# Attention phase: Vector-engine steps for the row-maximum and output chains spread across the score-maximum units, with `nmp_ready` folded into `max_chain`

A Trainium2 kernel in raw Bass, reviewed for correctness before it was run.

## The reference

~~~python
import numpy as np
import jax
import jax.numpy as jnp
def _softmax(x, axis=-1):
    return jax.nn.softmax(x, axis=axis)
def _gelu(x):
    return jax.nn.gelu(x, approximate=True)
def _silu(x):
    return jax.nn.silu(x)
def _sigmoid(x):
    return jax.nn.sigmoid(x)
def _layernorm(x, axis=-1, eps=1e-05):
    m = jnp.mean(x, axis=axis, keepdims=True)
    v = jnp.var(x, axis=axis, keepdims=True)
    return (x - m) / jnp.sqrt(v + eps)
def _scatter_add(tgt, idx, src, axis=0):
    return tgt.at[idx].add(src)
def _segment_sum(src, seg, n):
    return jax.ops.segment_sum(src, seg, n)
kernel_name = 'mk_prb_d1_jaxref_r4_5b9f2b'
def setup_inputs(seed: int=0):
    np.random.seed(seed)
    _w = jnp.asarray
    def _L0_attn_setup():
        import jax, jax.numpy as jnp
        import numpy as np
        HIDDEN = 256
        HEADS = 16
        HEAD_DIM = HIDDEN // HEADS
        SCALE = HEAD_DIM ** (-0.5)
        key = jax.random.key(seed)
        ks = jax.random.split(key, 9)
        init = 1.0 / np.sqrt(HIDDEN)
        hidden_states = jax.random.normal(ks[0], (8, 256, HIDDEN), dtype=jnp.float32)
        def lin(k):
            kw, kb = jax.random.split(k)
            W = jax.random.uniform(kw, (HIDDEN, HIDDEN), jnp.float32, -init, init)
            b = jax.random.uniform(kb, (HIDDEN,), jnp.float32, -init, init)
            return (W, b)
        Wq, bq = lin(ks[1])
        Wk, bk = lin(ks[2])
        Wv, bv = lin(ks[3])
        Wo, bo = lin(ks[4])
        return {'hidden_states': hidden_states, 'Wq': Wq, 'bq': bq, 'Wk': Wk, 'bk': bk, 'Wv': Wv, 'bv': bv, 'Wo': Wo, 'bo': bo}
    _L0_attn_in = _L0_attn_setup()
    def _L0_ffn_setup():
        import jax, jax.numpy as jnp
        import numpy as np
        import math
        GOLDEN_CENTER = 1.0 / math.e
        GOLDEN_LOWER = 0.5 - math.log(4.0 / 3.0)
        GOLDEN_UPPER = 0.5
        B, T, D = (4, 512, 256)
        E = 8
        I = 1024 // (E // 2)
        def _routing_weights(x, Wr, temperature):
            inh = jax.nn.sigmoid(x @ Wr / temperature)
            in_zone = (inh >= GOLDEN_LOWER) & (inh <= GOLDEN_UPPER)
            dist = jnp.abs(inh - GOLDEN_CENTER)
            w = jnp.exp(-dist / 0.1) * in_zone.astype(x.dtype)
            wsum = w.sum(axis=-1, keepdims=True)
            no_expert = wsum < 1e-08
            fb = jnp.exp(-dist / 0.3)
            _, top2 = jax.lax.top_k(fb, 2)
            fb_mask = jax.nn.one_hot(top2, E, dtype=x.dtype).sum(axis=-2)
            fb_w = fb * fb_mask
            fb_w = fb_w / jnp.clip(fb_w.sum(axis=-1, keepdims=True), 1e-08)
            w = jnp.where(no_expert, fb_w, w)
            wsum = w.sum(axis=-1, keepdims=True)
            return w / jnp.clip(wsum, 1e-08)
        key = jax.random.key(seed)
        k = jax.random.split(key, 6)
        s_d = 1.0 / math.sqrt(D)
        s_i = 1.0 / math.sqrt(I)
        return {'x': jax.random.normal(k[0], (B, T, D), jnp.float32), 'Wg': jax.random.normal(k[1], (E, D, I), jnp.float32) * s_d, 'Wu': jax.random.normal(k[2], (E, D, I), jnp.float32) * s_d, 'Wd': jax.random.normal(k[3], (E, I, D), jnp.float32) * s_i, 'Wr': jax.random.normal(k[4], (D, E), jnp.float32) * s_d, 'temperature': jnp.ones((1,), jnp.float32)}
    _L0_ffn_in = _L0_ffn_setup()
    _d = {'L0_attn_hidden_states': _L0_attn_in['hidden_states'], 'L0_attn_Wq': _L0_attn_in['Wq'], 'L0_attn_bq': _L0_attn_in['bq'], 'L0_attn_Wk': _L0_attn_in['Wk'], 'L0_attn_bk': _L0_attn_in['bk'], 'L0_attn_Wv': _L0_attn_in['Wv'], 'L0_attn_bv': _L0_attn_in['bv'], 'L0_attn_Wo': _L0_attn_in['Wo'], 'L0_attn_bo': _L0_attn_in['bo'], 'L0_ffn_Wg': _L0_ffn_in['Wg'], 'L0_ffn_Wu': _L0_ffn_in['Wu'], 'L0_ffn_Wd': _L0_ffn_in['Wd'], 'L0_ffn_Wr': _L0_ffn_in['Wr'], 'L0_ffn_temperature': _L0_ffn_in['temperature']}
    _x0 = _d['L0_attn_hidden_states']
    _d['L0_attn_hidden_states'] = jax.random.normal(jax.random.fold_in(jax.random.key(seed), 1), (2, 4096, 256), dtype=_x0.dtype)
    del _x0
    return _d
def reference(L0_attn_hidden_states, L0_attn_Wq, L0_attn_bq, L0_attn_Wk, L0_attn_bk, L0_attn_Wv, L0_attn_bv, L0_attn_Wo, L0_attn_bo, L0_ffn_Wg, L0_ffn_Wu, L0_ffn_Wd, L0_ffn_Wr, L0_ffn_temperature):
    def _L0_attn_ref(hidden_states, Wq, bq, Wk, bk, Wv, bv, Wo, bo):
        import jax, jax.numpy as jnp
        import numpy as np
        HIDDEN = 256
        HEADS = 16
        HEAD_DIM = HIDDEN // HEADS
        SCALE = HEAD_DIM ** (-0.5)
        b, s, d = hidden_states.shape
        q = (hidden_states @ Wq.T + bq).reshape(b, s, HEADS, HEAD_DIM)
        k = (hidden_states @ Wk.T + bk).reshape(b, s, HEADS, HEAD_DIM)
        v = (hidden_states @ Wv.T + bv).reshape(b, s, HEADS, HEAD_DIM)
        q = q * SCALE
        scores = jnp.einsum('bqhd,bkhd->bhqk', q, k)
        probs = jax.nn.softmax(scores.astype(jnp.float32), axis=-1).astype(scores.dtype)
        out = jnp.einsum('bhqk,bkhd->bqhd', probs, v).reshape(b, s, d)
        return out @ Wo.T + bo
    def _L0_ffn_ref(x, Wg, Wu, Wd, Wr, temperature):
        import jax, jax.numpy as jnp
        import numpy as np
        import math
        GOLDEN_CENTER = 1.0 / math.e
        GOLDEN_LOWER = 0.5 - math.log(4.0 / 3.0)
        GOLDEN_UPPER = 0.5
        B, T, D = (4, 512, 256)
        E = 8
        I = 1024 // (E // 2)
        def _routing_weights(x, Wr, temperature):
            inh = jax.nn.sigmoid(x @ Wr / temperature)
            in_zone = (inh >= GOLDEN_LOWER) & (inh <= GOLDEN_UPPER)
            dist = jnp.abs(inh - GOLDEN_CENTER)
            w = jnp.exp(-dist / 0.1) * in_zone.astype(x.dtype)
            wsum = w.sum(axis=-1, keepdims=True)
            no_expert = wsum < 1e-08
            fb = jnp.exp(-dist / 0.3)
            _, top2 = jax.lax.top_k(fb, 2)
            fb_mask = jax.nn.one_hot(top2, E, dtype=x.dtype).sum(axis=-2)
            fb_w = fb * fb_mask
            fb_w = fb_w / jnp.clip(fb_w.sum(axis=-1, keepdims=True), 1e-08)
            w = jnp.where(no_expert, fb_w, w)
            wsum = w.sum(axis=-1, keepdims=True)
            return w / jnp.clip(wsum, 1e-08)
        weights = _routing_weights(x, Wr, temperature)
        gate = jnp.einsum('btd,edi->beti', x, Wg)
        up = jnp.einsum('btd,edi->beti', x, Wu)
        h = jax.nn.silu(gate) * up
        e_out = jnp.einsum('beti,eid->betd', h, Wd)
        out = jnp.einsum('bte,betd->btd', weights, e_out)
        return out
    x = L0_attn_hidden_states
    xn = _layernorm(x, axis=-1)
    x = x + _L0_attn_ref(xn, L0_attn_Wq, L0_attn_bq, L0_attn_Wk, L0_attn_bk, L0_attn_Wv, L0_attn_bv, L0_attn_Wo, L0_attn_bo) + _L0_ffn_ref(xn, L0_ffn_Wg, L0_ffn_Wu, L0_ffn_Wd, L0_ffn_Wr, L0_ffn_temperature)
    return x
_drawn_inputs = setup_inputs
def setup_inputs(seed=0):
    import zlib
    import numpy as np
    out = dict(_drawn_inputs(seed))
    spreads = {}
    factors = {'L0_attn_Wq': 8.0,
     'L0_attn_bq': 8.0,
     'L0_attn_Wk': 8.0,
     'L0_attn_bk': 64.0,
     'L0_attn_Wv': 6.714,
     'L0_attn_bv': 2.761,
     'L0_attn_bo': 3.59}
    for name, (base, spread) in spreads.items():
        noise = np.random.default_rng([zlib.crc32(name.encode()), seed]).standard_normal(out[name].shape)
        drawn = base * np.exp(spread * noise) if base else spread * noise
        out[name] = jnp.asarray(drawn.astype(out[name].dtype))
    for name, factor in factors.items():
        out[name] = (out[name] * factor).astype(out[name].dtype)
    return out
~~~

## The kernel before

This version passed the check below.

Parts that the change does not touch are left out, as marked.

~~~python
import concourse.bass as bass
from concourse import mybir
from contextlib import ExitStack
F32 = mybir.dt.float32
BF16 = mybir.dt.bfloat16
F32R = mybir.dt.float32r
ALU = mybir.AluOpType
ACT = mybir.ActivationFunctionType
AX = mybir.AxisListType
P = 128
B, S, D = 2, 4096, 256
H, HD = 16, 16
E, FI = 8, 256
TOK = B * S
KC = D // P
GT = 512
NG = TOK // GT
TPG = GT // P
NT = TOK // P
HEADS = B * H
QB = S // GT
KB = S // P
QUAD = 4
QUADS = KB // QUAD
MAXW = 1024
MAXU = S // MAXW
UNITS = TPG * MAXU
PAIRS = ((0, 0), (0, 1), (1, 0), (1, 1), (0, 2), (2, 0))
ROWS = len(PAIRS) * HD
ROWSM = ROWS + 2
VC = 32
PRING = 2 * QUAD
SCALE = HD ** -0.5
EPS = 1e-5
CENTER, LOWER, UPPER = 0.36787944117144233, 0.5 - 0.28768207245178085, 0.5
TINY = 1e-8
DMA = 16
def tools(nc, ctx):
    def sb(name, shape, dt):
        return ctx.enter_context(nc.sbuf_tensor(name, shape, dt))
    def pb(name, shape, dt):
        return ctx.enter_context(nc.psum_tensor(name, shape, dt))
    def sem(name):
        return ctx.enter_context(nc.semaphore(name))
    return sb, pb, sem
def wait_alone(engine, sem, value, passed):
    engine.wait_ge(sem, value)
    engine.sem_inc(passed, 1)
def product(nc, out, lhs, rhs, low_low=False):
# ... lines 50 to 54 left out
def setup_phase(nc, a, c):
    with ExitStack() as ctx:
# ... lines 57 to 77 left out
        def _(sp):
            for n, name in enumerate(("Wq", "Wk", "Wv", "Wo")):
                sp.dma_start(wnat[:, n, :, :], a[name].rearrange("(c p) i -> p c i", p=P)).then_inc(s_w, DMA)
            sp.dma_start(bq[:, :], a["bq"].rearrange("(c p) -> p c", p=P), allow_slow_non_contiguous=True).then_inc(s_small, DMA)
            sp.dma_start(c.bk[:, :], a["bk"].rearrange("(c p) -> p c", p=P), allow_slow_non_contiguous=True).then_inc(s_small, DMA)
            sp.dma_start(c.bv[:, :], a["bv"].partition_broadcast(P)).then_inc(s_small, DMA)
            sp.dma_start(c.bo[:, :], a["bo"].partition_broadcast(P)).then_inc(s_small, DMA)
# ... lines 85 to 87 left out
        def _(pool):
# ... lines 89 to 95 left out
            pool.wait_ge(s_ehigh, 3 * 2)
            nc.gpsimd.tensor_tensor(c.experts[1][:, 2, E - 2:, :, :], raw[2][:, E - 2:, :, :], c.experts[0][:, 2, E - 2:, :, :], ALU.subtract).then_inc(s_id, 1)
        @block.tensor
        def _(pe):
# ... lines 100 to 121 left out
        def _(dve):
            for n in range(3):
                for i in range(KC):
                    u = KC * n + i
                    dve.wait_ge(s_high, u + 1)
                    nc.vector.tensor_tensor(c.wT[n][1][:, i, :], psT[u % 2][:, 0:D], c.wT[n][0][:, i, :], ALU.subtract).then_inc(s_low, 1)
            for i in range(KC):
                u = KC * 3 + i
# ... lines 130 to 135 left out
            nc.vector.tensor_scalar(c.bqs[:, :], bq[:, :], SCALE, None, ALU.mult).then_inc(s_const, 1)
            nc.vector.reciprocal(c.rtemp[:, :], temp[:, :]).then_inc(s_const, 1)
            nc.vector.tensor_copy(c.wr[0][:, :, :], wr[:, :, :]).then_inc(s_const, 1)
            dve.wait_ge(s_const, 5)
            nc.vector.tensor_tensor(c.wr[1][:, :, :], wr[:, :, :], c.wr[0][:, :, :], ALU.subtract).then_inc(s_const, 1)
            for n in range(3):
                for half, e0 in enumerate((0, E // 2)):
                    e1 = E - 2 if n == 2 and e0 else e0 + E // 2
                    dve.wait_ge(s_ehigh, 2 * n + half + 1)
                    nc.vector.tensor_tensor(c.experts[1][:, n, e0:e1, :, :], raw[n][:, e0:e1, :, :], c.experts[0][:, n, e0:e1, :, :],
                                            ALU.subtract).then_inc(s_const, 1)
MISC = (("x", 0, "dve"), ("x", 1, "dve"), ("route", 0, "dve"), ("q", 0, "act"), ("q", 1, "act"),
        ("k", 0, "act"), ("k", 1, "act"), ("v", 0, "dve"), ("v", 1, "dve"))
MISC_AFTER = {1: (0, 1), 2: (2,), 3: (3, 4), 5: (5, 6), 7: (7, 8)}
MISC_ACT = sum(m[2] == "act" for m in MISC)
MISC_DVE = len(MISC) - MISC_ACT
SPLITS = 2 * KC
LINKS = 25
def emptied(n):
    return sum(m[2] == MISC[n][2] for m in MISC[:n + 1])
def token_phase(nc, a, c):
    with ExitStack() as ctx:
# ... lines 158 to 208 left out
        def rolled(engine, before, body):
            before()
            with engine.Fori(0, NG // 2 - 1) as gg:
                body(2 * gg, 0, False, True)
                body(2 * gg + 1, 1, False, True)
            body(NG - 2, 0, False, False)
            body(NG - 1, 1, True, False)
        def tokens_of(dram, g):
            return dram[bass.ds(g * GT, GT), :].rearrange("(t p) d -> p t d", p=P)
# ... lines 218 to 261 left out
        def _(pe):
            def misc_unit(g, par, n, first):
# ... lines 264 to 275 left out
                elif kind == "route":
                    pe.wait_ge(misc_dve, g * MISC_DVE + KC)
                    for t in range(TPG):
                        last = product(nc, bank[:, t * E:(t + 1) * E], tile_of(xT[par], t), pieces(c.wr), low_low=True)
                elif kind in "qk":
                    last = product(nc, bank[:, :], pieces(c.wT["qk".index(kind)], i * P, P), pieces(xT[par]))
# ... lines 282 to 302 left out
            def before():
                for n in range(len(MISC)):
                    misc_unit(0, 0, n, True)
            def body(g, par, last, more):
                for e in range(E):
# ... lines 308 to 362 left out
        def _(pool):
            def base_start(g, par):
                pool.wait_ge(x_loaded[par], (g // 2 + 1) * DMA)
                pool.wait_ge(base_stored[par], (g // 2 + 1) * DMA)
                for t in range(TPG):
                    ins = nc.gpsimd.tensor_tensor(base[par][:, t, :], x_in[par][:, t, :], c.bo[:, :], ALU.add)
                ins.then_inc(base_init, 1)
            def misc_unit(g, n):
                kind, i, _ = MISC[n]
                if kind in ("q", "k"):
# ... lines 373 to 376 left out
                    nc.gpsimd.tensor_tensor(part[u % 2][:, 2, :], rest[u % 2][:, :], part[u % 2][:, 1, :],
                                            ALU.subtract).then_inc(parts_ready, 1)
            def before():
                pool.sem_inc(parts_ready, 2)
# ... lines 381 to 384 left out
            def body(g, par, last, more):
                for e in range(E):
                    for half in range(KC):
                        pool.wait_ge(hh_ready, (g * E + e) * KC + half + 1)
                        nc.gpsimd.tensor_tensor(hid[e % 2][1][:, half, :], hraw[half][:, :], hid[e % 2][0][:, half, :],
                                                ALU.subtract).then_inc(hl_ready, 1)
                    if not last:
                        if e == 0:
# ... lines 393 to 397 left out
        def _(dve):
            def step(instruction, s, value):
                instruction.then_inc(s, 1)
                dve.wait_ge(s, value)
            def norm(g, par, first):
                dve.wait_ge(x_loaded[par], (g // 2 + 1) * DMA)
# ... lines 404 to 410 left out
                dve.wait_ge(std_done, g + 1)
                step(nc.vector.reciprocal(rstd[:, :], std[:, :]), vchain, g * LINKS + 2)
                if not first:
                    dve.wait_ge(misc_dve, (g - 1) * MISC_DVE + KC)
                for t in range(TPG):
                    ins = nc.vector.tensor_scalar(xn[:, t, :], x_in[par][:, t, :], mv[:, t, 0:1], rstd[:, t:t + 1],
                                                  ALU.subtract, ALU.mult)
                ins.then_inc(xn_done, 1)
            def route(g, par, n):
                count = [2]
                def link(instruction):
                    count[0] += 1
                    step(instruction, vchain, g * LINKS + count[0])
                z, ez, den, inh, off, dist, w, fb, zone, rank = (rt[:, i, :, :] for i in range(10))
                wsum, none, some, fsum, total, rtotal = (rs[:, i, :] for i in range(6))
# ... lines 426 to 431 left out
                dve.wait_ge(exp_given, g * 3 + 1)
                link(nc.vector.tensor_scalar(den, ez, 1.0, None, ALU.add))
                link(nc.vector.reciprocal(inh, den))
                link(nc.vector.tensor_scalar(off, inh, CENTER, None, ALU.subtract))
                nc.vector.scalar_tensor_tensor(out=dist, in0=off, scalar=-1.0, in1=off, op0=ALU.mult, op1=ALU.max).then_inc(dist_ready, 1)
                link(nc.vector.tensor_scalar(zone, inh, UPPER, None, ALU.is_le))
                link(nc.vector.scalar_tensor_tensor(out=zone, in0=inh, scalar=LOWER, in1=zone, op0=ALU.is_ge, op1=ALU.mult))
                dve.wait_ge(exp_given, g * 3 + 3)
                link(nc.vector.tensor_tensor(w, w, zone, ALU.mult))
                link(nc.vector.tensor_reduce(wsum, w, AX.X, ALU.add))
                link(nc.vector.tensor_scalar(none, wsum, TINY, None, ALU.is_lt))
                nc.vector.tensor_scalar(some, none, -1.0, 1.0, ALU.mult, ALU.add)
                for t in range(TPG):
                    mine = fb[:, t, :].unsqueeze(2).broadcast_to([P, E, E])
# ... lines 446 to 451 left out
                link(ins)
                link(nc.vector.tensor_tensor(beats[:, 0, :, :, :], beats[:, 0, :, :, :], beats[:, 1, :, :, :], ALU.max))
                link(nc.vector.tensor_reduce(rank, beats[:, 0, :, :, :], AX.X, ALU.add))
                link(nc.vector.scalar_tensor_tensor(out=fb, in0=rank, scalar=2.0, in1=fb, op0=ALU.is_lt, op1=ALU.mult))
                link(nc.vector.tensor_reduce(fsum, fb, AX.X, ALU.add))
                link(nc.vector.tensor_scalar(fsum, fsum, TINY, None, ALU.max))
                link(nc.vector.reciprocal(total, fsum))
                link(nc.vector.tensor_tensor(total, total, none, ALU.mult))
                nc.vector.tensor_tensor(w, w, over(some), ALU.mult)
                link(nc.vector.tensor_tensor(fb, fb, over(total), ALU.mult))
                link(nc.vector.tensor_tensor(w, w, fb, ALU.add))
                link(nc.vector.tensor_reduce(wsum, w, AX.X, ALU.add))
                link(nc.vector.tensor_scalar(rtotal, wsum, TINY, None, ALU.max))
                return w, rtotal, over, link, count
            def misc_unit(g, par, n):
                kind, i, _ = MISC[n]
                if kind == "x":
                    dve.wait_ge(xh_ready, g * KC + i + 1)
                    nc.vector.tensor_tensor(xT[par][1][:, i, :], misc[(par * len(MISC) + n) % 2][:, :], xT[par][0][:, i, :],
                                            ALU.subtract).then_inc(misc_dve, 1)
                elif kind == "route":
                    w, rtotal, over, link, count = route(g, par, n)
                    link(nc.vector.reciprocal(rs[:, 0, :], rtotal))
                    link(nc.vector.tensor_tensor(wts[par][:, :, :], w, over(rs[:, 0, :]), ALU.mult))
                    assert count[0] == LINKS, count
                elif kind in ("q", "k"):
                    u = (0 if kind == "q" else KC) + i
                    dve.wait_ge(misc_act, g * MISC_ACT + emptied(n))
                    dve.wait_ge(parts_ready, g * SPLITS + u + 1)
                    nc.vector.tensor_tensor(rest[u % 2][:, :], full[u % 2][:, :], part[u % 2][:, 0, :],
                                            ALU.subtract).then_inc(rest_ready, 1)
                elif kind == "v":
                    dve.wait_ge(misc_full, g * len(MISC) + n + 1)
                    bank = misc[(par * len(MISC) + n) % 2]
                    dve.wait_ge(v_stored[i], (g + 1) * DMA)
                    nc.vector.tensor_tensor(v_sb[i][:, :, :], bank[:, :].rearrange("p (t d) -> p t d", d=D),
                                            c.bv[:, :].unsqueeze(1).broadcast_to([P, 2, D]), ALU.add).then_inc(misc_dve, 1)
            def add_expert(g, par, e):
                idx = g * E + e
                dve.wait_ge(down_used, idx * 2 + 2)
                if e == 0:
                    dve.wait_ge(base_init, g + 1)
                for hf in range(2):
                    dve.wait_ge(down_full, idx * 2 + hf + 1)
                    for j in range(2):
                        t = 2 * hf + j
                        ins = nc.vector.scalar_tensor_tensor(out=base[par][:, t, :], in0=down[hf][:, j, :], scalar=wts[par][:, t, e:e + 1],
                                                             in1=base[par][:, t, :], op0=ALU.mult, op1=ALU.add)
                    ins.then_inc(down_used, 1)
            def before():
                dve.sem_inc(rest_ready, 2)
                dve.sem_inc(hid_ready, 2)
                dve.sem_inc(down_used, 2)
                norm(0, 0, True)
                for n in range(len(MISC)):
                    misc_unit(0, 0, n)
            def body(g, par, last, more):
                for e in range(E):
                    for half in range(KC):
                        dve.wait_ge(silu_done, (g * E + e) * KC + half + 1)
                        dve.wait_ge(hl_ready, (g * E + e) * KC + half + 1)
                        nc.vector.tensor_tensor(hraw[half][:, :], gated[half][:, :], up[half][:, :], ALU.mult).then_inc(hid_ready, 1)
                    if e:
                        add_expert(g, par, e - 1)
                    if not last:
                        if e == 0:
                            norm(g + 1, 1 - par, False)
                        for n in MISC_AFTER.get(e, ()):
                            misc_unit(g + 1, 1 - par, n)
                add_expert(g, par, E - 1)
            rolled(dve, before, body)
def attention_phase(nc, a, c):
    with ExitStack() as ctx:
        sb, pb, sem = tools(nc, ctx)
        RING = 2
        kr = sb("kr", [P, RING * S], BF16)
        qr = sb("qr", [P, RING * S], BF16)
        pr = sb("pr", [P, PRING, GT], F32)
        v_all = sb("v_all", [P, NT, D], F32)
        vst = [sb(f"vst{i}", [P, KB - QUAD, VC], F32) for i in range(2)]
        vtail = sb("vtail", [P, QUAD, VC], F32)
        oT = sb("oT", [P, GT], F32)
        mx = sb("mx", [P, TPG, MAXU], F32)
        nm = sb("nm", [P, TPG], F32)
        nmp = sb("nmp", [P, TPG, 2], BF16)
        osum = sb("osum", [P, TPG, HD + 1], F32)
        rden = sb("rden", [P, TPG], F32)
        sc = [pb(f"sc{i}", [P, MAXW], F32) for i in range(2)]
        st = [pb(f"st{i}", [P, GT], F32) for i in range(2)]
        pv = pb("pv", [P, GT], F32)
        post = pb("post", [P, GT], F32)
        loaded = sem("loaded")
        v_loaded = sem("v_loaded")
        v_cols = sem("v_columns_set")
        ones_set = sem("ones_set")
        sc_full = sem("sc_full")
        sc_read = sem("sc_read")
        nmp_ready = sem("nmp_ready")
        mt_full = sem("mt_full")
        m_rows = sem("m_rows")
        st_full = sem("st_full")
        exp_done = sem("exp_done")
        pv_done = sem("pv_done")
        pv_read = sem("pv_read")
        o_full = sem("o_full")
        o_read = sem("o_read")
        v_ready = sem("v_ready")
        vt_ready = sem("vt_ready")
        passed = sem("passed_a")
        max_chain, out_chain = sem("max_chain"), sem("out_chain")
        LOADS = 2 * len(PAIRS)
        LEAD = 2
        block = ctx.enter_context(nc.Block())
        def rolled(engine, slot):
            slot(0, 0, 0, False, True, True)
            with engine.Fori(1, QB) as qb:
                slot(0, qb, 0, True, True, True)
            with engine.Fori(0, HEADS // 2 - 1) as i:
                with engine.Fori(0, QB) as qb:
                    slot(2 * i + 1, qb, 1, True, True, True)
                with engine.Fori(0, QB) as qb:
                    slot(2 * i + 2, qb, 0, True, True, True)
            with engine.Fori(0, QB - LEAD) as qb:
                slot(HEADS - 1, qb, 1, True, True, True)
            slot(HEADS - 1, QB - 2, 1, True, True, False)
            slot(HEADS - 1, QB - 1, 1, True, False, False)
        def ring(stage):
            return (stage % RING) * S
        @block.sync
        def _(sp):
            def load(n):
                h, tok = n % H, (n // H) * S
                for w, dst in ((0, qr), (1, kr)):
                    for i, pair in enumerate(PAIRS):
                        sp.dma_start(dst[i * HD:(i + 1) * HD, bass.ds(ring(n), S)],
                                     c.parts_d[w, pair[w], bass.ds(h * HD, HD), bass.ds(tok, S)]).then_inc(loaded, DMA)
            load(0)
            sp.dma_start(v_all[:, :, :], c.v_d.rearrange("(t p) d -> p t d", p=P)).then_inc(v_loaded, DMA)
            sp.wait_ge(loaded, LOADS * DMA)
            load(1)
            with sp.Fori(RING, HEADS) as n:
                wait_alone(sp, loaded, n * LOADS * DMA, passed)
                wait_alone(sp, st_full, (n - RING + 1) * QB * KB, passed)
                load(n)
        @block.gpsimd
        def _(pool):
            def v_of(n, k0, k1):
                return v_all[:, bass.ds((n // H) * KB + k0, k1 - k0), bass.ds((n % H) * HD, HD)]
            def tail(n):
                nc.gpsimd.tensor_copy(vtail[:, :, 0:HD], v_of(n, KB - QUAD, KB)).then_inc(vt_ready, 1)
            def main(n, par):
                nc.gpsimd.tensor_copy(vst[par][:, :, 0:HD], v_of(n, 0, KB - QUAD)).then_inc(v_ready, 1)
            for v in (vst[0], vst[1], vtail):
                nc.gpsimd.memset(v[:, :, HD:HD + 1], 1.0).then_inc(v_cols, 1)
                nc.gpsimd.memset(v[:, :, HD + 1:VC], 0.0).then_inc(v_cols, 1)
            pool.wait_ge(v_loaded, DMA)
            main(0, 0)
            tail(0)
            main(1, 1)
            def stage(n, par):
                wait_alone(pool, pv_done, n * QB * QUADS + 2, passed)
                tail(n)
                main(n + 1, 1 - par)
            with pool.Fori(0, HEADS // 2 - 1) as i:
                stage(2 * i + 1, 1)
                stage(2 * i + 2, 0)
            pool.wait_ge(pv_done, (HEADS - 1) * QB * QUADS + 2)
            tail(HEADS - 1)
        @block.tensor
        def _(pe):
            def max_unit(n, u):
                t, k = divmod(u, MAXU)
                stage, qb = n // QB, n % QB
                pe.wait_ge(sc_read, n * UNITS + u + 1)
                for j in range(MAXW // GT):
                    last = nc.tensor.matmul(sc[u % 2][:, j * GT:(j + 1) * GT],
                                            qr[0:ROWS, bass.ds(ring(stage) + qb * GT + t * P, P)],
                                            kr[0:ROWS, bass.ds(ring(stage) + k * MAXW + j * GT, GT)], start=True, stop=True)
                last.then_inc(sc_full, 1)
            def max_rows(n):
                pe.wait_ge(nmp_ready, n + 1)
                for t in range(TPG):
                    last = nc.tensor.matmul(post[ROWS:ROWSM, t * P:(t + 1) * P], nmp[:, t, :], c.identb[:, :], start=True, stop=True)
                last.then_inc(mt_full, 1)
            def scores(stage, qb, kb):
                n = (stage * QB + qb) * KB + kb
                pe.wait_ge(exp_done, n + 1)
                nc.tensor.matmul(st[kb % 2][:, :], kr[0:ROWSM, bass.ds(ring(stage) + kb * P, P)],
                                 qr[0:ROWSM, bass.ds(ring(stage) + qb * GT, GT)], start=True, stop=True).then_inc(st_full, 1)
            def times_v(quad, v, exps):
                pe.wait_ge(exp_done, exps + 2)
                for j in range(QUAD):
                    last = nc.tensor.matmul(pv[VC * j:VC * (j + 1), :], v[:, j, :], pr[:, (quad % 2) * QUAD + j, :],
                                            start=(quad == 0), stop=(quad == QUADS - 1))
                last.then_inc(pv_done, 1)
            def out_back(s):
                pe.wait_ge(pv_read, s + 1)
                for t in range(TPG):
                    last = nc.tensor.transpose(post[:, t * P:(t + 1) * P], oT[:, t * P:(t + 1) * P], c.ident[:, :])
                last.then_inc(o_full, 1)
            pe.sem_inc(pv_done, 2)
            pe.wait_ge(v_cols, 6)
            pe.wait_ge(ones_set, 1)
            pe.wait_ge(loaded, LOADS * DMA)
            for n in range(LEAD):
                for u in range(UNITS):
                    max_unit(n, u)
            max_rows(0)
            def slot(stage, qb, par, pending_out, pending_max, maxima):
                s = stage * QB + qb
                pe.wait_ge(m_rows, s + 1)
                if maxima:
                    pe.wait_ge(loaded, ((s + LEAD) // QB + 1) * LOADS * DMA)
                for quad in range(QUADS):
                    scores(stage, qb, 4 * quad)
                    scores(stage, qb, 4 * quad + 1)
                    if maxima:
                        max_unit(s + LEAD, 2 * quad)
                        max_unit(s + LEAD, 2 * quad + 1)
                    scores(stage, qb, 4 * quad + 2)
                    scores(stage, qb, 4 * quad + 3)
                    if quad == 0 and pending_out:
                        pe.wait_ge(vt_ready, (s - 1) // QB + 1)
                        times_v(QUADS - 1, vtail, s * KB)
                    if quad == 1:
                        pe.wait_ge(v_ready, stage + 1)
                        if pending_out:
                            pe.wait_ge(pv_read, s)
                    if quad:
                        times_v(quad - 1, vst[par][:, (quad - 1) * QUAD:quad * QUAD, :], s * KB + quad * QUAD)
                    if quad == 2 and pending_out:
                        out_back(s - 1)
                    if quad == 4 and pending_max:
                        if pending_out:
                            pe.wait_ge(o_read, s)
                        max_rows(s + 1)
            rolled(pe, slot)
            pe.wait_ge(vt_ready, HEADS)
            times_v(QUADS - 1, vtail, HEADS * QB * KB)
            pe.wait_ge(o_read, HEADS * QB - 1)
            out_back(HEADS * QB - 1)
        @block.scalar
        def _(act):
            act.sem_inc(exp_done, 2)
            def sums_read(s):
                act.wait_ge(pv_done, (s + 1) * QUADS + 2)
                nc.scalar.activation(oT[:, :], pv[:, :], ACT.Identity).then_inc(pv_read, 1)
            def rows_kept(n):
                act.wait_ge(mt_full, n + 1)
                nc.scalar.activation(qr[ROWS:ROWSM, bass.ds(ring(n // QB) + (n % QB) * GT, GT)],
                                     post[ROWS:ROWSM, :], ACT.Identity).then_inc(m_rows, 1)
            rows_kept(0)
            def slot(stage, qb, par, pending_out, pending_max, maxima):
                s = stage * QB + qb
                for kb in range(KB):
                    if kb % QUAD == 0:
                        act.wait_ge(pv_done, s * QUADS + kb // QUAD + 1)
                    act.wait_ge(st_full, s * KB + kb + 1)
                    nc.scalar.activation(pr[:, kb % PRING, :], st[kb % 2][:, :], ACT.Exp).then_inc(exp_done, 1)
                    if kb == QUAD - 1 and pending_out:
                        sums_read(s - 1)
                    if kb == 6 * QUAD - 1 and pending_max:
                        rows_kept(s + 1)
            rolled(act, slot)
            sums_read(HEADS * QB - 1)
        @block.vector
        def _(dve):
            dve.sem_inc(sc_read, 2)
            dve.sem_inc(out_chain, 1)
            nc.vector.memset(kr[ROWS:ROWSM, :], 1.0).then_inc(ones_set, 1)
            def step(instruction, s, value):
                instruction.then_inc(s, 1)
                dve.wait_ge(s, value)
            def max_unit(n, u):
                dve.wait_ge(sc_full, n * UNITS + u + 1)
                nc.vector.reduce_max(mx[:, u // MAXU, u % MAXU:u % MAXU + 1], sc[u % 2][:, :], AX.X).then_inc(sc_read, 1)
            def maxima_done(n):
                dve.wait_ge(sc_read, (n + 1) * UNITS + 2)
                step(nc.vector.tensor_reduce(nm[:, :], mx[:, :, :], AX.X, ALU.max, negate=True), max_chain, 2 * n + 1)
                if not isinstance(n, int) or n:
                    dve.wait_ge(mt_full, n)
                step(nc.vector.tensor_copy(nmp[:, :, 0], nm[:, :]), max_chain, 2 * n + 2)
                nc.vector.tensor_tensor(nmp[:, :, 1], nm[:, :], nmp[:, :, 0], ALU.subtract).then_inc(nmp_ready, 1)
            def output_kept(s):
                stage, qb = s // QB, s % QB
                dve.wait_ge(out_chain, 2 * s + 1)
                dve.wait_ge(o_full, s + 1)
                o = post[:, :].rearrange("p (t j v) -> p t v j", t=TPG, v=VC)[:, :, 0:HD + 1, :]
                step(nc.vector.tensor_reduce(osum[:, :, :], o, AX.X, ALU.add), o_read, s + 1)
                step(nc.vector.reciprocal(rden[:, :], osum[:, :, HD]), out_chain, 2 * s + 2)
                nc.vector.tensor_tensor(c.attn[:, bass.ds((stage // H) * KB + qb * TPG, TPG), bass.ds((stage % H) * HD, HD)],
                                        osum[:, :, 0:HD], rden[:, :].unsqueeze(2).broadcast_to([P, TPG, HD]),
                                        ALU.mult).then_inc(out_chain, 1)
            def maxima_of(n, units):
                for u in units:
                    max_unit(n, u)
                if units[-1] == UNITS - 1:
                    maxima_done(n)
            for n in range(LEAD):
                maxima_of(n, range(UNITS))
            def slot(stage, qb, par, pending_out, pending_max, maxima):
                s = stage * QB + qb
                for quad in range(QUADS):
                    if maxima:
                        maxima_of(s + LEAD, (2 * quad, 2 * quad + 1))
                    if quad == 2 and pending_out:
                        output_kept(s - 1)
            rolled(dve, slot)
            output_kept(HEADS * QB - 1)
def output_phase(nc, a, c):
    with ExitStack() as ctx:
        sb, pb, sem = tools(nc, ctx)
        base = [sb(f"o_base{i}", [P, TPG, D], F32) for i in range(2)]
        att = [sb(f"att{i}", [P, TPG, D], F32) for i in range(2)]
        attT = [sb(f"attT{i}", [P, KC, GT], F32) for i in range(2)]
        tp = [[pb(f"tp{i}{k}", [P, GT], F32) for k in range(KC)] for i in range(2)]
        ob = [[pb(f"ob{i}{k}", [P, 2, D], F32) for k in range(2)] for i in range(2)]
        passed = sem("passed_o")
        base_in = [sem(f"base_in{i}") for i in range(2)]
        stored = [sem(f"stored{i}") for i in range(2)]
        att_ready = sem("att_ready")
        tp_full = sem("tp_full")
        attT_ready = sem("attT_ready")
        ob_full = sem("ob_full")
        sum_ready = sem("sum_ready")
        block = ctx.enter_context(nc.Block())
        def tokens_of(dram, g):
            return dram[bass.ds(g * GT, GT), :].rearrange("(t p) d -> p t d", p=P)
        def rolled(engine, body):
            with engine.Fori(0, NG // 2 - 1) as gg:
                body(2 * gg, 0, True)
                body(2 * gg + 1, 1, True)
            body(NG - 2, 0, True)
            body(NG - 1, 1, False)
        @block.sync
        def _(sp):
            def load(g, par):
                wait_alone(sp, stored[par], (g // 2 + 1) * DMA, passed)
                sp.dma_start(base[par][:, :, :], tokens_of(c.base_d, g)).then_inc(base_in[par], DMA)
            def body(g, par, more):
                if more:
                    load(g + 1, 1 - par)
                wait_alone(sp, sum_ready, g + 1 + 2, passed)
                sp.dma_start(tokens_of(a["out"], g), base[par][:, :, :]).then_inc(stored[par], DMA)
            sp.sem_inc(stored[0], DMA)
            sp.sem_inc(stored[1], DMA)
            load(0, 0)
            rolled(sp, body)
            for i in range(2):
                sp.wait_ge(stored[i], (NG // 2 + 1) * DMA)
        @block.gpsimd
        def _(pool):
            def body(g, par, more):
                wait_alone(pool, attT_ready, g * KC + 2, passed)
                nc.gpsimd.tensor_copy(att[par][:, :, :], c.attn[:, bass.ds(g * TPG, TPG), :]).then_inc(att_ready, 1)
            rolled(pool, body)
        @block.tensor
        def _(pe):
            def turn(g, par):
                pe.wait_ge(att_ready, g + 1)
                for k in range(KC):
                    pe.wait_ge(attT_ready, g * KC + k + 1)
                    for t in range(TPG):
                        last = nc.tensor.transpose(tp[par][k][:, t * P:(t + 1) * P], att[par][:, t, k * P:(k + 1) * P], c.ident[:, :])
                    last.then_inc(tp_full, 1)
            def body(g, par, more):
                if more:
                    turn(g + 1, 1 - par)
                pe.wait_ge(attT_ready, g * KC + KC + 4)
                pe.wait_ge(sum_ready, g + 1)
                for t in range(TPG):
                    for k in range(KC):
                        last = nc.tensor.matmul(ob[par][t // 2][:, t % 2, :], attT[par][:, k, t * P:(t + 1) * P], c.woT[:, k, :],
                                                start=(k == 0), stop=(k == KC - 1))
                last.then_inc(ob_full, 1)
            turn(0, 0)
            rolled(pe, body)
        @block.scalar
        def _(act):
            def body(g, par, more):
                for k in range(KC):
                    act.wait_ge(tp_full, g * KC + k + 1)
                    if k == 0:
                        act.wait_ge(sum_ready, g + 1)
                    nc.scalar.activation(attT[par][:, k, :], tp[par][k][:, :], ACT.Identity).then_inc(attT_ready, 1)
            act.sem_inc(attT_ready, 4)
            rolled(act, body)
        @block.vector
        def _(dve):
            def body(g, par, more):
                dve.wait_ge(ob_full, g + 1)
                dve.wait_ge(base_in[par], (g // 2 + 1) * DMA)
                for i in range(2):
                    ins = nc.vector.tensor_tensor(base[par][:, 2 * i:2 * i + 2, :], ob[par][i][:, :, :], base[par][:, 2 * i:2 * i + 2, :], ALU.add)
                ins.then_inc(sum_ready, 1)
            dve.sem_inc(sum_ready, 2)
            rolled(dve, body)
class Kept:
    pass
def layer(nc, x, Wq, bq, Wk, bk, Wv, bv, Wo, bo, Wg, Wu, Wd, Wr, temperature, out):
    a = {"x": x.rearrange("b s d -> (b s) d"), "Wq": Wq, "bq": bq, "Wk": Wk, "bk": bk, "Wv": Wv, "bv": bv, "Wo": Wo, "bo": bo,
         "Wg": Wg, "Wu": Wu, "Wd": Wd, "Wr": Wr, "temperature": temperature, "out": out.rearrange("b s d -> (b s) d")}
    c = Kept()
    c.parts_d = nc.dram_tensor("parts_d", (2, 3, D, TOK), BF16, kind="Internal").ap()
    c.base_d = nc.dram_tensor("base_d", (TOK, D), F32, kind="Internal").ap()
    c.v_d = nc.dram_tensor("v_d", (TOK, D), F32, kind="Internal").ap()
    with ExitStack() as ctx:
# ... lines 859 to 873 left out
        c.attn = ctx.enter_context(nc.sbuf_tensor("attn", [P, NT, D], F32))
        attention_phase(nc, a, c)
        output_phase(nc, a, c)
_INS = ["L0_attn_hidden_states", "L0_attn_Wq", "L0_attn_bq", "L0_attn_Wk", "L0_attn_bk", "L0_attn_Wv", "L0_attn_bv", "L0_attn_Wo",
        "L0_attn_bo", "L0_ffn_Wg", "L0_ffn_Wu", "L0_ffn_Wd", "L0_ffn_Wr", "L0_ffn_temperature"]
def kernel(**inputs):
# ... lines 880 to 884 left out
    for name in _INS:
        arr = _np.ascontiguousarray(inputs[name])
        arrays[f"in_{name}"] = arr
        args.append(nc.dram_tensor(f"in_{name}", arr.shape, mybir.dt.from_np(arr.dtype), kind="ExternalInput").ap())
    args.append(nc.dram_tensor("out_0", (B, S, D), F32, kind="ExternalOutput").ap())
# ... lines 890 to 892 left out
~~~

## The change

The Vector engine used to stop after each short dependent step of the maximum and output chains, waiting for its own result before taking other work. The change splits these chains into `negated`, `high_part`, `low_part` and `added`, `inverted`, `kept`. It places the steps between independent `max_unit` reductions, so that a predecessor's latency is hidden by useful work. `nmp_ready` is folded into `max_chain`, which now counts three per query block, and the wait for each step moves to its consumer.

~~~diff
--- before.py
+++ after.py
@@ -545,9 +545,8 @@
         v_cols = sem("v_columns_set")
         ones_set = sem("ones_set")
         sc_full = sem("sc_full")
         sc_read = sem("sc_read")
-        nmp_ready = sem("nmp_ready")
         mt_full = sem("mt_full")
         m_rows = sem("m_rows")
         st_full = sem("st_full")
         exp_done = sem("exp_done")
@@ -557,11 +556,13 @@
         o_read = sem("o_read")
         v_ready = sem("v_ready")
         vt_ready = sem("vt_ready")
         passed = sem("passed_a")
-        max_chain, out_chain = sem("max_chain"), sem("out_chain")
+        max_chain = sem("max_chain")
+        out_chain = sem("out_chain")
         LOADS = 2 * len(PAIRS)
         LEAD = 2
+        OUT_AT = 5
         block = ctx.enter_context(nc.Block())
         def rolled(engine, slot):
             slot(0, 0, 0, False, True, True)
             with engine.Fori(1, QB) as qb:
@@ -628,9 +629,9 @@
                                             qr[0:ROWS, bass.ds(ring(stage) + qb * GT + t * P, P)],
                                             kr[0:ROWS, bass.ds(ring(stage) + k * MAXW + j * GT, GT)], start=True, stop=True)
                 last.then_inc(sc_full, 1)
             def max_rows(n):
-                pe.wait_ge(nmp_ready, n + 1)
+                pe.wait_ge(max_chain, 3 * n + 3)
                 for t in range(TPG):
                     last = nc.tensor.matmul(post[ROWS:ROWSM, t * P:(t + 1) * P], nmp[:, t, :], c.identb[:, :], start=True, stop=True)
                 last.then_inc(mt_full, 1)
             def scores(stage, qb, kb):
@@ -718,47 +719,65 @@
         def _(dve):
             dve.sem_inc(sc_read, 2)
             dve.sem_inc(out_chain, 1)
             nc.vector.memset(kr[ROWS:ROWSM, :], 1.0).then_inc(ones_set, 1)
-            def step(instruction, s, value):
-                instruction.then_inc(s, 1)
-                dve.wait_ge(s, value)
             def max_unit(n, u):
                 dve.wait_ge(sc_full, n * UNITS + u + 1)
                 nc.vector.reduce_max(mx[:, u // MAXU, u % MAXU:u % MAXU + 1], sc[u % 2][:, :], AX.X).then_inc(sc_read, 1)
-            def maxima_done(n):
+            def negated(n):
                 dve.wait_ge(sc_read, (n + 1) * UNITS + 2)
-                step(nc.vector.tensor_reduce(nm[:, :], mx[:, :, :], AX.X, ALU.max, negate=True), max_chain, 2 * n + 1)
+                nc.vector.tensor_reduce(nm[:, :], mx[:, :, :], AX.X, ALU.max, negate=True).then_inc(max_chain, 1)
+            def high_part(n):
+                dve.wait_ge(max_chain, 3 * n + 1)
                 if not isinstance(n, int) or n:
                     dve.wait_ge(mt_full, n)
-                step(nc.vector.tensor_copy(nmp[:, :, 0], nm[:, :]), max_chain, 2 * n + 2)
-                nc.vector.tensor_tensor(nmp[:, :, 1], nm[:, :], nmp[:, :, 0], ALU.subtract).then_inc(nmp_ready, 1)
-            def output_kept(s):
-                stage, qb = s // QB, s % QB
+                nc.vector.tensor_copy(nmp[:, :, 0], nm[:, :]).then_inc(max_chain, 1)
+            def low_part(n):
+                dve.wait_ge(max_chain, 3 * n + 2)
+                nc.vector.tensor_tensor(nmp[:, :, 1], nm[:, :], nmp[:, :, 0], ALU.subtract).then_inc(max_chain, 1)
+            def added(s):
                 dve.wait_ge(out_chain, 2 * s + 1)
                 dve.wait_ge(o_full, s + 1)
                 o = post[:, :].rearrange("p (t j v) -> p t v j", t=TPG, v=VC)[:, :, 0:HD + 1, :]
-                step(nc.vector.tensor_reduce(osum[:, :, :], o, AX.X, ALU.add), o_read, s + 1)
-                step(nc.vector.reciprocal(rden[:, :], osum[:, :, HD]), out_chain, 2 * s + 2)
+                nc.vector.tensor_reduce(osum[:, :, :], o, AX.X, ALU.add).then_inc(o_read, 1)
+            def inverted(s):
+                dve.wait_ge(o_read, s + 1)
+                nc.vector.reciprocal(rden[:, :], osum[:, :, HD]).then_inc(out_chain, 1)
+            def kept(s):
+                stage, qb = s // QB, s % QB
+                dve.wait_ge(out_chain, 2 * s + 2)
                 nc.vector.tensor_tensor(c.attn[:, bass.ds((stage // H) * KB + qb * TPG, TPG), bass.ds((stage % H) * HD, HD)],
                                         osum[:, :, 0:HD], rden[:, :].unsqueeze(2).broadcast_to([P, TPG, HD]),
                                         ALU.mult).then_inc(out_chain, 1)
-            def maxima_of(n, units):
-                for u in units:
+            for n in range(LEAD):
+                for u in range(UNITS):
                     max_unit(n, u)
-                if units[-1] == UNITS - 1:
-                    maxima_done(n)
-            for n in range(LEAD):
-                maxima_of(n, range(UNITS))
+                negated(n)
+                if n < LEAD - 1:
+                    high_part(n)
+                    low_part(n)
             def slot(stage, qb, par, pending_out, pending_max, maxima):
                 s = stage * QB + qb
-                for quad in range(QUADS):
+                for u in range(UNITS):
                     if maxima:
-                        maxima_of(s + LEAD, (2 * quad, 2 * quad + 1))
-                    if quad == 2 and pending_out:
-                        output_kept(s - 1)
+                        max_unit(s + LEAD, u)
+                    if pending_max:
+                        if u == 0:
+                            high_part(s + 1)
+                        if u == 1:
+                            low_part(s + 1)
+                    if pending_out:
+                        if u == OUT_AT:
+                            added(s - 1)
+                        if u == OUT_AT + 2:
+                            inverted(s - 1)
+                        if u == OUT_AT + 3:
+                            kept(s - 1)
+                if maxima:
+                    negated(s + LEAD)
             rolled(dve, slot)
-            output_kept(HEADS * QB - 1)
+            for last_step in (added, inverted, kept):
+                last_step(HEADS * QB - 1)
 def output_phase(nc, a, c):
     with ExitStack() as ctx:
         sb, pb, sem = tools(nc, ctx)
         base = [sb(f"o_base{i}", [P, TPG, D], F32) for i in range(2)]
~~~

## The check

The check is the build for the chip, then a run in the instruction-level simulator with its race detector on. The run must end, and the outputs must be finite and agree with the reference within bounds. The ways it can end:

A. it passes
B. a data race: two accesses to the same memory (SBUF, PSUM or DRAM) that nothing orders, a PSUM bank conflict among them
C. a semaphore race: a wait that different increments can meet, or an increment or clear that is not ordered with a wait and can change what the wait sees
D. deadlock or hang: instructions wait on each other for ever, whether the build finds the cycle, the simulator stops, or the run times out
E. NaN or inf turns up in an output or on the way
F. wrong values: finite, but they differ from the reference by more than the check allows
G. a read of memory that was never written or still holds another tile's data, or an access out of bounds
H. the build refuses the kernel: no space, an operand or instruction that the hardware rules do not allow, or a check of the builder such as low-precision accumulation
I. the chip stops the program with an error

## The review, before the run

The PE, ACT, Pool and SP programs are unchanged, except that `max_rows` now waits on `max_chain` instead of `nmp_ready`. The risk therefore lies in the Vector program.

**`max_chain` counts.** In the prologue, `negated(0)`, `high_part(0)` and `low_part(0)` give 1, 2, 3, and `negated(1)` gives 4. Slot 0 waits for 4 in `high_part(1)` and for 5 in `low_part(1)`, which brings 6. `negated(2)` brings 7, and slot 1 waits for 3·2+1 = 7. PE waits for `3 * n + 3`, which is `low_part(n)`. All increments come from one in-order engine. The last `negated` is for 255 in slot 253, and slot 254 finishes 255. Safe.

**`out_chain` and `o_read`.** `out_chain` starts at 1. `added(s)` waits for 2s+1, `inverted` brings 2s+2, `kept` waits for that and brings 2s+3. `o_read` reaches s+1 before `inverted(s)`. The tail runs the three steps for 255. Safe.

**Deadlock.**
- `high_part(s+1)` needs `mt_full >= s+1`, which is `max_rows(s)` in the previous PE slot, or the PE prologue for s=0.
- `low_part(s+1)` follows unit 1, which PE issues in quad 0. PE needs it in quad 4.
- `added(s-1)` follows unit 5, and `out_back(s-1)` comes in quad 2 after PE has issued units 4 and 5. PE's unit 7 needs only unit 5 read, so no cycle forms.

**`post`.** `max_rows(s+1)` still waits for `o_read >= s`, and `out_back` comes after `m_rows`. No bank changes owner differently from before.

**`nmp`.** The overwrite waits for `mt_full`. The low part waits for the high part.

**`nm`.** `low_part(s+1)` reads it at u=1. `negated(s+2)` overwrites it after waiting for `sc_read` of units 2 to 15, which complete later on the same engine. Ordered.

**`osum`, `rden`.** `added(s)` waits explicitly for `kept(s-1)` through `out_chain, 2 * s + 1`. Ordered.

**`mx`, the least trusted place.** `negated(n)` reads the whole `mx[:, :, :]`. Formerly `step(...)` put a `max_chain` wait right after that reduction, so the next block's first `reduce_max` could not start before the read had completed.

Now `negated(s + LEAD)` ends the slot. The next slot begins with `max_unit(s + LEAD, 0)` for its own s, which writes `mx[:, 0, 0:1]`. Only afterwards does `high_part` wait for `max_chain, 3 * n + 1`.

The first case is `negated(1)` followed by `max_unit(2, 0)` in slot 0. The latter waits only for `sc_full >= 33`. PE gives that after `sc_read >= 33`, which means 31 of the 32 prologue reductions are done. `negated(1)` comes after the 32nd and increments only `max_chain`. PE has by then waited for at most `max_chain >= 3`, while `negated(1)` brings 4. No semaphore path runs from the read of `mx` to the write. The pattern repeats every slot with maxima, and only unit 0 is exposed.

A strictly in-order pipeline would probably still give correct values, since the reduction streams its inputs first. The Trainium skill's VectorE page shows that back-to-back Vector instructions are not a visibility fence, though its measurements are read-after-write. The question is whether the detector accepts program order for write-after-read. The code's own `out_chain, 2 * s + 1` wait guards exactly such a same-engine overwrite of `osum`, which suggests it does not. Waiting for `max_chain` before unit 0 would close the gap.

**Shapes and numerics.** Operands and arithmetic are unchanged. `3 * n` with a loop register has the same form as the former `2 * n`.

Chances: A 0.35, B 0.57, C 0.03, D 0.02, E 0.005, F 0.01, G 0.005, H 0.01, I 0.00.

Forecast: B

## The result

The version failed with a data race.

~~~text
RaceCondition: Single-core race (core 0)
WRITE(mx) without proper synchronization with prior op READ(mx) which is DVE instruction #1753, but this WRITE is only synchronized with DVE instructions through #1752.
Prior Instruction I-8328 : DVE TensorReduce wait:S[sc_read]>=34 out=[dt.float32@nm_set:[[4, 128], [1, 4]]] in=[dt.float32@mx_set:[[16, 128], [4, 4], [1, 4]]] op=AluOpType.max axis=AxisListType.X negate=True  update:S[max_chain]++1
Current Instruction I-8330 : DVE TensorReduce wait:S[sc_full]>=33 out=[dt.float32@mx_set:[[16, 128], [1, 1]]] in=[dt.float32@sc0_set:[[1024, 128], [1, 1024]]] op=AluOpType.max axis=AxisListType.X  update:S[sc_read]++1
~~~

## The repair

A later version passed the same check. Against the failing version:

~~~diff
--- before.py
+++ after.py
@@ -715,18 +715,20 @@
                         rows_kept(s + 1)
             rolled(act, slot)
             sums_read(HEADS * QB - 1)
         @block.vector
         def _(dve):
             dve.sem_inc(sc_read, 2)
             dve.sem_inc(out_chain, 1)
             nc.vector.memset(kr[ROWS:ROWSM, :], 1.0).then_inc(ones_set, 1)
             def max_unit(n, u):
+                if u == 0 and (not isinstance(n, int) or n):
+                    dve.wait_ge(max_chain, 3 * n - 2)
                 dve.wait_ge(sc_full, n * UNITS + u + 1)
                 nc.vector.reduce_max(mx[:, u // MAXU, u % MAXU:u % MAXU + 1], sc[u % 2][:, :], AX.X).then_inc(sc_read, 1)
             def negated(n):
                 dve.wait_ge(sc_read, (n + 1) * UNITS + 2)
                 nc.vector.tensor_reduce(nm[:, :], mx[:, :, :], AX.X, ALU.max, negate=True).then_inc(max_chain, 1)
             def high_part(n):
                 dve.wait_ge(max_chain, 3 * n + 1)
                 if not isinstance(n, int) or n:
                     dve.wait_ge(mt_full, n)
~~~

## Why

**The fault.** `negated(n)` reads all of `mx` and signals only `max_chain`:

`nc.vector.tensor_reduce(nm[:, :], mx[:, :, :], AX.X, ALU.max, negate=True).then_inc(max_chain, 1)`

The next block's first `max_unit` overwrites a column of `mx`, and its only wait is `dve.wait_ge(sc_full, n * UNITS + u + 1)`. Except after `negated(0)`, nothing between the two waits on `max_chain`.

**The message, counted out.** `UNITS` is 4·4 = 16.
- The prior instruction waits for `S[sc_read]>=34`. That is `(n + 1) * UNITS + 2` with n = 1, so it is `negated(1)`, the last step of the prologue.
- The current instruction waits for `S[sc_full]>=33`. That is `n * UNITS + u + 1` with n = 2, u = 0, so it is `max_unit(2, 0)` in slot 0. It writes `mx[:, 0, 0:1]`, the single column in the tool's `[[16, 128], [1, 1]]`.

The Vector engine's own wait for `sc_read >= 34` proves that all 32 prologue reductions are complete. In code order the last of them stands immediately before `negated(1)`, which agrees with "through #1752" against a prior read at #1753.

The wait for `sc_full >= 33` adds nothing. PE issues that unit after `sc_read >= 33`, and by then PE has waited on `max_chain` only to 3, in `max_rows(0)`. `negated(1)` brings `max_chain` to 4. The read is therefore exactly one instruction beyond what any semaphore proves.

**Why this is the first place.** After `negated(0)` the prologue runs `high_part(0)`, which waits for `max_chain >= 1` before `max_unit(1, 0)`. After `negated(1)` the guard `if n < LEAD - 1` skips that step. Inside a slot, `high_part(s + 1)` comes after unit 0, so units 1 to 15 are covered and unit 0 is not. By the code, every later slot with `maxima` has the same gap; the run stopped at the first.

**What the old code had.** `step(...)` followed the same reduction with a wait for `2 * n + 1` on `max_chain`. That wait served the next chain step, and also protected `mx` from the following block. Moving the wait to the consumer of `nm` kept the first duty and dropped the second for unit 0 of the following block.

**The repair.** In `max_unit` it adds, for u = 0 and nonzero n:

`dve.wait_ge(max_chain, 3 * n - 2)`

`negated(n - 1)` brings the count to 3(n − 1) + 1 = 3n − 2, so the wait is met exactly when the read of `mx` is complete. For n = 2 the value is 4. For n = 1 it repeats what `high_part(0)` has already established. Block 0 has no earlier reader and is exempt. The increment comes from an earlier instruction on the same engine, so no cycle can form.

This is a cure: it waits for completion of the conflicting read. It puts back the latency of `negated` before unit 0, while the other chain steps stay interleaved. In slots with `maxima`, the wait in `high_part` is now redundant. In slot 254, which runs no units, it is still needed.

The repair is this one wait. The renumbered `max_chain`, the removal of `nmp_ready`, `OUT_AT` and the split output chain all stand unchanged in the passing version, so none of them causes a failure in this check.

**Not settled.** No output values from the failing version are shown, and no timing shows what the added wait costs.

## On a chip

Harm on a chip is not shown, and the code makes it look unlikely: `negated` streams only 16 elements of `mx` per partition, while the later instruction must reduce 1024 PSUM elements before it writes its one column. The Trainium skill's page "VectorE: DVE Perf Modes" says the drain between Vector instructions is not a data-visibility fence, but its measurements concern a read after a write, whereas this is a write after a read. The order is therefore unproven rather than known to fail.

## The review in hindsight

The review forecast B and named the exact pair, `negated(1)` and `max_unit(2, 0)`, with the right values 33 and 4.

The deciding step was to ask what the removed wait had protected besides its obvious consumer: "Formerly `step(...)` put a `max_chain` wait right after that reduction, so the next block's first `reduce_max` could not start before the read had completed." It then checked `sc_full` through PE's `sc_read` and PE's own waits on `max_chain`, and found that neither reached the read.

It left open whether the detector accepts program order for a write after a read on one engine. It took the explicit `out_chain, 2 * s + 1` wait, which guards the same kind of overwrite of `osum`, as a sign that it does not. The result confirms that reading.

One detail was incomplete. It credited the write with 31 of 32 reductions, through PE. The Vector engine's own wait for 34 proves all 32, which fits the tool's "through #1752". The conclusion does not change.

## What to carry to other kernels

When a wait is moved from just after a producer to its next consumer, list every buffer the producer reads as well as the one it writes. The old wait may also have kept a later instruction from overwriting an input. The race detector here did not accept program order on one engine for a write after a read, so check that some wait at or before the overwriting instruction proves that the reader has completed. Check prologue, loop and tail separately: here a step skipped for the last prologue block exposed the gap first.
